# Expert-phase matmuls over packed high/low down weights, and an output phase that gathers every tile without a ring

A Trainium2 kernel in raw Bass, reviewed for correctness before it was run.

## The reference

~~~python
import numpy as np
import jax
import jax.numpy as jnp
def _softmax(x, axis=-1):
    return jax.nn.softmax(x, axis=axis)
def _gelu(x):
    return jax.nn.gelu(x, approximate=True)
def _silu(x):
    return jax.nn.silu(x)
def _sigmoid(x):
    return jax.nn.sigmoid(x)
def _layernorm(x, axis=-1, eps=1e-05):
    m = jnp.mean(x, axis=axis, keepdims=True)
    v = jnp.var(x, axis=axis, keepdims=True)
    return (x - m) / jnp.sqrt(v + eps)
def _scatter_add(tgt, idx, src, axis=0):
    return tgt.at[idx].add(src)
def _segment_sum(src, seg, n):
    return jax.ops.segment_sum(src, seg, n)
kernel_name = 'mk_adj_ffn_d1_adj_r2_2548f5'
def setup_inputs(seed: int=0):
    np.random.seed(seed)
    _w = jnp.asarray
    def _rec_inputs():
        import jax
        import jax.numpy as jnp
        _gk = jax.random.key(seed)
        x = -0.0002928 + 1 * jax.random.normal(jax.random.fold_in(_gk, 1), (8192, 128), jnp.float32)
        _w = (1.0 + jnp.arange(8192, dtype=jnp.float32)) ** (-0.5)
        _w = _w / _w.mean()
        _pij = jnp.clip(0.000488281 * _w[:, None] * _w[None, :], 0.0, 1.0)
        _a = jax.random.uniform(jax.random.fold_in(_gk, 2), (8192, 8192)) < _pij
        _a = jnp.logical_or(_a, jnp.eye(8192, dtype=bool))
        _af = _a.astype(jnp.float32)
        _af = _af * jax.random.uniform(jax.random.fold_in(_gk, 3), (8192, 8192), jnp.float32, 0.05, 6.10351e-05)
        adj = _af
        return (x, adj)
    x, adj = _rec_inputs()
    def _L0_gnn_setup():
        import jax, jax.numpy as jnp
        import numpy as np
        N_NODES = 8192
        D_FEAT = 128
        key = jax.random.key(seed)
        k1, k2, k3, k4 = jax.random.split(key, 4)
        X = jax.random.normal(k1, (N_NODES, D_FEAT), dtype=jnp.float32)
        A_hat = jax.random.uniform(k2, (N_NODES, N_NODES), dtype=jnp.float32) / N_NODES
        w = jax.random.uniform(k3, (N_NODES,), dtype=jnp.float32)
        W_agg = jax.random.normal(k4, (D_FEAT, D_FEAT), dtype=jnp.float32) / np.sqrt(D_FEAT)
        return {'X': X, 'A_hat': A_hat, 'w': w, 'W_agg': W_agg}
    _L0_gnn_all = _L0_gnn_setup()
    _L0_gnn_in = {k: v for k, v in _L0_gnn_all.items() if k in ('w', 'W_agg')}
    del _L0_gnn_all
    def _L0_ffn_setup():
        import jax, jax.numpy as jnp
        import numpy as np
        C = 128
        HID = 512
        E = 8
        TEMP = 1.0
        key = jax.random.key(seed)
        ks = jax.random.split(key, 7)
        x = jax.random.normal(ks[0], (8, 8192, C), dtype=jnp.float32)
        W1 = jax.random.normal(ks[1], (C, HID), dtype=jnp.float32) * 0.02
        b1 = jnp.zeros((HID,), dtype=jnp.float32)
        Wg = jax.random.normal(ks[2], (HID, E), dtype=jnp.float32) * 0.02
        bg = jnp.zeros((E,), dtype=jnp.float32)
        Wd = jax.random.normal(ks[3], (E, HID, C), dtype=jnp.float32) * 0.02
        bd = jnp.zeros((E, C), dtype=jnp.float32)
        return {'x': x, 'W1': W1, 'b1': b1, 'Wg': Wg, 'bg': bg, 'Wd': Wd, 'bd': bd}
    _L0_ffn_all = _L0_ffn_setup()
    _L0_ffn_in = {k: v for k, v in _L0_ffn_all.items() if k in ('W1', 'b1', 'Wg', 'bg', 'Wd', 'bd')}
    del _L0_ffn_all
    return {'x': x, 'adj': adj, 'L0_gnn_w': _L0_gnn_in['w'], 'L0_gnn_W_agg': _L0_gnn_in['W_agg'], 'L0_ffn_W1': _L0_ffn_in['W1'], 'L0_ffn_b1': _L0_ffn_in['b1'], 'L0_ffn_Wg': _L0_ffn_in['Wg'], 'L0_ffn_bg': _L0_ffn_in['bg'], 'L0_ffn_Wd': _L0_ffn_in['Wd'], 'L0_ffn_bd': _L0_ffn_in['bd']}
def reference(x, adj, L0_gnn_w, L0_gnn_W_agg, L0_ffn_W1, L0_ffn_b1, L0_ffn_Wg, L0_ffn_bg, L0_ffn_Wd, L0_ffn_bd):
    import jax
    import jax.numpy as jnp
    def _L0_gnn_ref(X, A_hat, w, W_agg):
        import jax, jax.numpy as jnp
        import numpy as np
        N_NODES = 8192
        D_FEAT = 128
        agg = jnp.matmul(jnp.matmul(A_hat, X), W_agg)
        agg = jax.nn.relu(agg)
        s = jax.nn.sigmoid(w)[:, None]
        return s * agg + (1.0 - s) * X
    def _L0_ffn_ref(x, W1, b1, Wg, bg, Wd, bd):
        import jax, jax.numpy as jnp
        import numpy as np
        C = 128
        HID = 512
        E = 8
        TEMP = 1.0
        orig_shape = x.shape
        xf = x.reshape(-1, orig_shape[-1])
        H = jax.nn.gelu(xf @ W1 + b1, approximate=False)
        probs = jax.nn.softmax((H @ Wg + bg) / TEMP, axis=-1)
        assign = jnp.argmax(probs, axis=-1)
        out = jnp.zeros_like(xf)
        for e in range(Wd.shape[0]):
            y = H @ Wd[e] + bd[e]
            sel = (assign == e)[:, None]
            out = out + jnp.where(sel, probs[:, e:e + 1] * y, 0.0)
        return out.reshape(orig_shape)
    x = x + _L0_gnn_ref(_layernorm(x, axis=-1), adj, L0_gnn_w, L0_gnn_W_agg)
    x = x + _L0_ffn_ref(_layernorm(x, axis=-1)[None], L0_ffn_W1, L0_ffn_b1, L0_ffn_Wg, L0_ffn_bg, L0_ffn_Wd, L0_ffn_bd)[0]
    return x
_drawn_inputs = setup_inputs
def setup_inputs(seed=0):
    import zlib
    import numpy as np
    out = dict(_drawn_inputs(seed))
    spreads = {'L0_ffn_b1': (0.0, 0.8), 'L0_ffn_bg': (0.0, 0.594), 'L0_ffn_bd': (0.0, 0.8)}
    factors = {'L0_ffn_W1': 6.929, 'L0_ffn_Wg': 6.729, 'L0_ffn_Wd': 8.0}
    for name, (base, spread) in spreads.items():
        noise = np.random.default_rng([zlib.crc32(name.encode()), seed]).standard_normal(out[name].shape)
        drawn = base * np.exp(spread * noise) if base else spread * noise
        out[name] = jnp.asarray(drawn.astype(out[name].dtype))
    for name, factor in factors.items():
        out[name] = (out[name] * factor).astype(out[name].dtype)
    return out
~~~

## The kernel before

This version passed the check below.

Parts that the change does not touch are left out, as marked.

~~~python
from contextlib import ExitStack
import concourse.bass as bass
from concourse import mybir
F32 = mybir.dt.float32
F32R = mybir.dt.float32r
I32 = mybir.dt.int32
ALU = mybir.AluOpType
ACT = mybir.ActivationFunctionType
AX = mybir.AxisListType
P = 128
N = 8192
C = 128
HID = 512
E = 8
BLOCK = 512
BLOCKS = N // BLOCK
TILES = N // P
TPB = BLOCK // P
JB = 2
CHUNKS = TILES // JB
RAW = 8
RING = 4
HC = HID // P
UNITS = BLOCKS
CPU = TPB // JB
WAVE = 3
EPS = 1e-5
REC = 2 * C + 8
REGION = N + P
SPARE = E
ET = TILES + E
ROWS = E * REGION + SPARE * P
GT = 4
EG = ET // GT
OUT_RING = 8
PE_XNT, PE_H, PE_LT, PE_RANK = 4, 7, 12, 15
ACT_RELU, ACT_XNT, ACT_H, ACT_LT, ACT_TANH = 2, 6, 9, 13, 15
DVE_X1, DVE_AGGR, DVE_XN, DVE_XNT, DVE_SOFT, DVE_POS = 2, 3, 5, 7, 14, 18
W_STEP = 8
def build(nc, x, adj, w, W_agg, W1, b1, Wg, bg, Wd, bd, ident, rank, before, starts, tiles, out):
    with ExitStack() as ctx:
        def sb(name, shape, dt=F32):
            return ctx.enter_context(nc.sbuf_tensor(name, shape, dt))
        def bank(name):
            return ctx.enter_context(nc.psum_tensor(name, [P, BLOCK], F32))
        def sem(name):
            return ctx.enter_context(nc.semaphore(name))
        xw_hi = sb("xw_hi", [P, TILES, C], F32R)
        xw_lo = sb("xw_lo", [P, TILES, C], F32R)
        wd_hi = sb("wd_hi", [P, HC, E * C], F32R)
        wd_lo = sb("wd_lo", [P, HC, E * C], F32R)
        w1_hi = sb("w1_hi", [P, HID], F32R)
        w1_lo = sb("w1_lo", [P, HID], F32R)
        wagg = sb("wagg", [P, C])
        wg = sb("wg", [P, HC, E])
        b1c = sb("b1c", [P, HC])
        bgb = sb("bgb", [P, E])
        bdb = sb("bdb", [P, E * C])
        idn = sb("idn", [P, P])
        rnk = sb("rnk", [P, E])
        low_ones = sb("low_ones", [P, P])
        ones = sb("ones", [P, P])
        starts_sb = sb("starts_sb", [P, E])
        run = sb("run", [P, E])
        pos = sb("pos", [P, TILES])
        inc = sb("inc", [P, E - 1])
        pos_b = sb("pos_b", [P, TPB], I32)
        pos_q = sb("pos_q", [P, OUT_RING], I32)
        turn = sb("turn", [P, 1])
        zrec = sb("zrec", [P, REC])
        wcol = sb("wcol", [P, TILES])
        s = sb("s", [P, TILES])
        mv1 = sb("mv1", [P, TILES, 2])
        rs1 = sb("rs1", [P, TILES])
        skip_a = sb("skip_a", [P, TILES])
        skip_b = sb("skip_b", [P, TILES])
        expo = sb("expo", [P, TPB])
        eps = sb("eps", [P, TPB])
        raw = sb("raw", [P, RAW, JB, BLOCK])
        a_hi = sb("a_hi", [P, RING, JB, BLOCK], F32R)
        a_lo = sb("a_lo", [P, RING, JB, BLOCK], F32R)
        xb = sb("xb", [P, 2, TPB, C])
        h_f = sb("h_f", [P, 2, BLOCK])
# ... lines 84 to 104 left out
        cnt = sb("cnt", [P, E])
        nti = sb("nti", [P, E], I32)
        nt = sb("nt", [P, E])
        cum = sb("cum", [1, 2, 2 * E])
        tvec = sb("tvec", [1, ET])
        cmp = sb("cmp", [1, ET, E])
        et = sb("et", [1, ET])
        ft = sb("ft", [1, ET])
        row0 = sb("row0", [1, ET], I32)
        ecol = sb("ecol", [1, ET], I32)
        fill = sb("fill", [1, E], I32)
        raw_flat = raw[:].rearrange("p a b c -> p (a b c)")
        recs = raw_flat[:, 0:2 * GT * REC].rearrange("p (g k c) -> p g k c", g=2, k=GT)
        o = 2 * GT * REC
        ysum = raw_flat[:, o:o + 2 * GT * C].rearrange("p (g k c) -> p g k c", g=2, k=GT)
        o += 2 * GT * C
        outs = raw_flat[:, o:o + OUT_RING * C].rearrange("p (k c) -> p k c", c=C)
        o += OUT_RING * C
        move = raw_flat[:, o:o + TILES * (E - 1)].rearrange("p (t e) -> p t e", e=E - 1)
        o += TILES * (E - 1)
        shift = raw_flat[:, o:o + TILES]
        h_hi = a_hi[:].rearrange("p a b c -> p (a b c)").rearrange("p (g h n) -> p g h n", g=2, h=HC)
        h_lo = a_lo[:].rearrange("p a b c -> p (a b c)").rearrange("p (g h n) -> p g h n", g=2, h=HC)
        table = nc.dram_tensor("records", (ROWS, REC), F32).ap()
        results = nc.dram_tensor("results", (ET * P, C), F32).ap()
        agg = bank("agg")
        tb = bank("tb")
        hb = [bank("hb0"), bank("hb1")]
        yb = [bank("yb0"), bank("yb1")]
        lb = bank("lb")
        zb = bank("zb")
        ey = [yb[0], yb[1], agg, lb]
        relu_t = tmp[:, 0, :]
        pieces = [(W1, w1_hi[:], w1_lo[:])] + [
            (Wd[h, :, u * BLOCK:(u + 1) * BLOCK], wd_hi[:, h, u * BLOCK:(u + 1) * BLOCK],
             wd_lo[:, h, u * BLOCK:(u + 1) * BLOCK])
            for h in range(HC) for u in range(2)]
        smalls = [(wcol, w), (wagg, W_agg), (idn, ident), (wg, Wg), (b1c, b1), (bgb, bg), (bdb, bd),
                  (rnk, rank), (low_ones, before), (starts_sb, starts), (run, starts), (tvec, tiles)]
        small_in = sem("small_in")
        consts_done = sem("consts_done")
        s_done = sem("s_done")
        x_in = [sem(f"x_in{i}") for i in range(2)]
        su_st = sem("su_st")
        su_mv = sem("su_mv")
        su_veps = sem("su_veps")
# ... lines 151 to 192 left out
        SOFT = 14
# ... lines 194 to 200 left out
        ex_xlo = sem("ex_xlo")
        ex_h = sem("ex_h")
        ex_gelu = sem("ex_gelu")
        ex_hhi = sem("ex_hhi")
        ex_hlo = sem("ex_hlo")
        ex_y = sem("ex_y")
        ex_bd = sem("ex_bd")
        ex_sum = sem("ex_sum")
        res_out = [sem(f"res_out{i}") for i in range(2)]
        pos_taken = sem("pos_taken")
        out_in = [sem(f"out_in{i}") for i in range(OUT_RING)]
        out_done = [sem(f"out_done{i}") for i in range(OUT_RING)]
        block = ctx.enter_context(nc.Block())
        @block.sync
        def _(sp):
            def load(B, c):
                nc.sync.dma_start(raw[:, c % RAW], adj[B, c]).then_inc(raw_in[c % RAW], 16)
            for n in range(UNITS):
                if n >= 2:
                    sp.wait_ge(su_xn, (n - 1) * TPB)
                nc.sync.dma_start(xb[:, n % 2], x[:, n]).then_inc(x_in[n % 2], 16)
                for c in range(n * CPU, (n + 1) * CPU):
                    if c >= RAW:
                        sp.wait_ge(adj_lo, c - RAW + 1)
                    load(0, c)
            sp.wait_ge(su_xn, (UNITS - 1) * TPB)
            nc.sync.dma_start(xb[:, 0], x[:, 0]).then_inc(x_in[0], 16)
            with sp.Fori(1, BLOCKS) as B:
                for c in range(CHUNKS):
                    sp.wait_ge(adj_lo, B * CHUNKS + (c - RAW + 1))
                    load(B, c)
                    if c == CHUNKS // 2:
                        sp.wait_ge(x1_done, B * TPB)
                        nc.sync.dma_start(xb[:, 0], x[:, bass.ds(B, 1)].rearrange("p a t c -> p (a t) c")
                                          ).then_inc(x_in[0], 16)
            sp.wait_ge(tab_done, 1)
            sp.wait_ge(rec_out, 16 * TILES)
            for e in range(E):
                at = sp.value_load(fill[0:1, e:e + 1], min_val=e * REGION, max_val=e * REGION + N)
                nc.sync.dma_start(table[bass.ds(at, P), :], zrec[:]).then_inc(filled, 16)
            sp.wait_ge(filled, 16 * E)
            sp.wait_ge(spare_done, 16)
            def load_tiles(g, par, first=False):
                if not first:
                    sp.wait_ge(ex_sum, g * GT + (1 - 2) * GT)
                for k in range(GT):
                    at = sp.value_load(row0[0:1, bass.ds(g * GT + k, 1)], min_val=0, max_val=ROWS - P)
                    nc.sync.dma_start(recs[:, par, k, :], table[bass.ds(at, P), :]).then_inc(rec_in[par], 16)
            for g in range(2):
                load_tiles(g, g, True)
            with sp.Fori(1, EG // 2) as i:
                for par in range(2):
                    load_tiles(i * 2 + par, par)
            def put(i, q):
                sp.wait_ge(out_in[q], i * 16 + 16)
                nc.sync.dma_start(out[bass.ds(i * OUT_RING + q, 1)].rearrange("a p c -> (a p) c"), outs[:, q, :]
                                  ).then_inc(out_done[q], 16)
            with sp.Fori(0, TILES // OUT_RING) as i:
                for q in range(OUT_RING):
                    put(i, q)
            for q in range(OUT_RING):
                sp.wait_ge(out_done[q], 16 * (TILES // OUT_RING))
        @block.gpsimd
        def _(pool):
            nc.gpsimd.memset(expo[:], -0.5).then_inc(consts_done, 1)
            nc.gpsimd.memset(eps[:], EPS).then_inc(consts_done, 1)
            nc.gpsimd.memset(ones[:], 1.0).then_inc(consts_done, 1)
            nc.gpsimd.memset(zrec[:], 0.0).then_inc(consts_done, 1)
            nc.gpsimd.memset(eq[:], 0.0).then_inc(consts_done, 1)
            nc.gpsimd.memset(rec[:], 0.0).then_inc(consts_done, 1)
            nc.gpsimd.memset(cum[:], 0.0).then_inc(consts_done, 1)
            pool.wait_ge(consts_done, 7)
            def carry(signal, value, before):
                if before is not None:
                    pool.wait_ge(turned, before)
                pool.wait_ge(signal, value)
                nc.gpsimd.tensor_tensor(turn[:], eps[:, 0:1], eps[:, 0:1], ALU.add).then_inc(turned, 1)
            for n in range(UNITS):
                t0 = n * TPB
                pool.wait_ge(su_mv, (n + 1) * TPB)
                nc.gpsimd.tensor_tensor(rs1[:, t0:t0 + TPB], mv1[:, t0:t0 + TPB, 1], eps[:], ALU.add
                                        ).then_inc(su_veps, 1)
                pool.wait_ge(su_veps, n + 1)
                nc.gpsimd.tensor_tensor(rs1[:, t0:t0 + TPB], rs1[:, t0:t0 + TPB], expo[:], ALU.pow
                                        ).then_inc(su_rstd, 1)
                m = n - W_STEP + 2
                if 0 <= m < len(pieces):
                    if m >= 2:
                        pool.wait_ge(w_lo, m - 1)
                    nc.gpsimd.dma_start(stage[:, m % 2, :], pieces[m][0]).then_inc(w_in[m % 2], 16)
            def step(b, first=False):
                pool.wait_ge(mv_done, b * TPB + TPB)
                nc.gpsimd.tensor_tensor(veps[:], mv[:, :, 1], eps[:], ALU.add).then_inc(veps_done, 1)
                pool.wait_ge(veps_done, b + 1)
                nc.gpsimd.tensor_tensor(rstd[:], veps[:], expo[:], ALU.pow).then_inc(rstd_done, 1)
                pool.wait_ge(pos_done, b + 1)
                for k in range(TPB):
                    if not first or k:
# ... lines 299 to 302 left out
            step(0, True)
            with pool.Fori(1, BLOCKS) as b:
                step(b)
            by_tile = results[:, :].rearrange("(g k p) c -> g p k c", p=P, k=GT)
            def give(g, par):
                pool.wait_ge(ex_sum, g * GT + GT)
                nc.gpsimd.dma_start(by_tile[bass.ds(g, 1)].rearrange("a p k c -> (a p) k c"), ysum[:, par, :, :]
                                    ).then_inc(res_out[par], 16)
            with pool.Fori(0, EG // 2) as i:
                give(i * 2, 0)
                give(i * 2 + 1, 1)
            for par in range(2):
                pool.wait_ge(res_out[par], 16 * (EG // 2))
            pool.wait_ge(res_pos, 1)
            def take(i, q, first=False):
                if not first:
                    pool.wait_ge(out_done[q], i * 16)
                nc.gpsimd.tensor_copy(pos_q[:, q:q + 1], pos[:, bass.ds(i * OUT_RING + q, 1)]
                                      ).then_inc(pos_taken, 1)
                carry(pos_taken, i * OUT_RING + (q + 1), i * OUT_RING + (q + BLOCKS * TPB - 1))
                nc.gpsimd.indirect_dma_start(
                    outs[:, q, :], None, results[:, :], bass.IndirectOffsetOnAxis(ap=pos_q[:, q:q + 1], axis=0)
                ).then_inc(out_in[q], 16)
            for q in range(OUT_RING):
                take(0, q, True)
            with pool.Fori(1, TILES // OUT_RING) as i:
                for q in range(OUT_RING):
                    take(i, q)
        @block.scalar
        def _(act):
            for dst, src in smalls:
                nc.scalar.dma_start(dst[:], src).then_inc(small_in, 16)
            act.wait_ge(small_in, 16 * len(smalls))
            nc.scalar.activation(s[:], wcol[:], ACT.Sigmoid).then_inc(s_done, 1)
            act.wait_ge(consts_done, 7)
            nc.scalar.dma_start(table[E * REGION:ROWS, :].rearrange("(i p) c -> p i c", p=P),
                                zrec[:].unsqueeze(1).to_broadcast([P, SPARE, REC])).then_inc(spare_done, 16)
            def split(B, c, first=False):
                act.wait_ge(raw_in[c % RAW], B * (16 * CHUNKS // RAW) + 16 * (c // RAW + 1))
                if not (first and c < RING):
                    act.wait_ge(adj_mm, B * CHUNKS + (c - RING + 1))
                nc.scalar.activation(a_hi[:, c % RING], raw[:, c % RAW], ACT.Copy).then_inc(adj_hi, 1)
            for n in range(UNITS + WAVE):
                if n >= WAVE:
                    for c in range((n - WAVE) * CPU, (n - WAVE + 1) * CPU):
                        split(0, c, True)
                if 1 <= n <= UNITS:
                    act.wait_ge(su_tr, n)
                    if n >= 3:
                        act.wait_ge(su_xw, n - 2)
                    nc.scalar.copy(tmp[:, (n - 1) % 2, :], hb[(n - 1) % 2][:]).then_inc(su_xt, 1)
                if 2 <= n <= UNITS + 1:
                    t0 = (n - 2) * TPB
                    act.wait_ge(su_xw, n - 1)
                    nc.scalar.activation(xw_hi[:, t0:t0 + TPB, :], yb[n % 2][:], ACT.Copy).then_inc(su_hi, 1)
                m = n - W_STEP
                if 0 <= m < len(pieces):
                    act.wait_ge(w_in[m % 2], 16 * (m // 2 + 1))
                    nc.scalar.activation(pieces[m][1], stage[:, m % 2, :], ACT.Copy).then_inc(w_hi, 1)
            def step(b, B):
                for c in range(CHUNKS):
                    if B is not None:
                        split(B, c)
                    if c == ACT_RELU:
                        act.wait_ge(adj_mm, b * CHUNKS + CHUNKS)
                        nc.scalar.activation(relu_t, agg[:], ACT.Relu).then_inc(relu_done, 1)
                    if c == ACT_XNT:
                        act.wait_ge(xnt_ready, b + 1)
                        nc.scalar.activation(xnt_hi[:], tb[:], ACT.Copy).then_inc(xnt_hi_done, 1)
                    if ACT_H <= c < ACT_H + HC:
                        h = c - ACT_H
                        act.wait_ge(h_ready, b * HC + (h + 1))
                        if h >= 2:
                            act.wait_ge(logit_mm, b * HC + (h - 1))
                        nc.scalar.activation(h_f[:, h % 2, :], hb[h % 2][:], ACT.Gelu,
                                             bias=b1c[:, h:h + 1]).then_inc(gelu_done, 1)
                    if c == ACT_LT:
                        act.wait_ge(logit_mm, b * HC + HC)
                        nc.scalar.copy(lct[:], lb[0:E, :]).then_inc(lt_done, 1)
                    if c == ACT_TANH:
# ... lines 383 to 388 left out
            def front(g, par):
                act.wait_ge(ex_tr, g + 1)
                nc.scalar.activation(xnt_hi[:], tb[:], ACT.Copy).then_inc(ex_xhi, 1)
                for h in range(HC):
                    act.wait_ge(ex_h, g * HC + (h + 1))
                    if h >= 2:
                        act.wait_ge(ex_hlo, g * HC + (h - 1))
                    nc.scalar.activation(h_f[:, h % 2, :], hb[h % 2][:], ACT.Gelu, bias=b1c[:, h:h + 1]
                                         ).then_inc(ex_gelu, 1)
                    act.wait_ge(ex_gelu, g * HC + (h + 1))
                    nc.scalar.activation(h_hi[:, par, h, :], h_f[:, h % 2, :], ACT.Copy).then_inc(ex_hhi, 1)
            front(0, 0)
            with act.Fori(0, EG // 2 - 1) as i:
# ... lines 402 to 405 left out
        def _(dve):
# ... lines 407 to 410 left out
            for n in range(UNITS + WAVE):
# ... lines 412 to 432 left out
                    dve.wait_ge(x_in[n % 2], 16 * (n // 2 + 1))
                    for t in range(TPB):
                        nc.vector.bn_stats(st[:, n % 2, t, :], xb[:, n % 2, t, :]).then_inc(su_st, 1)
                    for t in range(TPB):
                        dve.wait_ge(su_st, n * TPB + t + 1)
                        nc.vector.bn_aggr(mv1[:, n * TPB + t, :], st[:, n % 2, t, :]).then_inc(su_mv, 1)
                m = n - W_STEP
                if 0 <= m < len(pieces):
                    dve.wait_ge(w_hi, m + 1)
                    nc.vector.tensor_tensor(pieces[m][2], stage[:, m % 2, :], pieces[m][1].bitcast(F32),
                                            ALU.subtract).then_inc(w_lo, 1)
            dve.wait_ge(s_done, 1)
            dve.wait_ge(su_rstd, UNITS)
            steps = [0]
            def one(ins):
                steps[0] += 1
                ins.then_inc(su_skip, 1)
                dve.wait_ge(su_skip, steps[0])
            one(nc.vector.tensor_scalar(skip_a[:], s[:], -1.0, 1.0, ALU.mult, ALU.add))
            one(nc.vector.tensor_tensor(skip_a[:], skip_a[:], rs1[:], ALU.mult))
            one(nc.vector.scalar_tensor_tensor(skip_b[:], mv1[:, :, 0], -1.0, skip_a[:], ALU.mult, ALU.mult))
            one(nc.vector.tensor_scalar(skip_a[:], skip_a[:], 1.0, None, ALU.add))
            def bc(v):
                return v[:].unsqueeze(2).to_broadcast([P, TPB, E])
            def row(v):
                return v[:].unsqueeze(1).to_broadcast([P, TPB, E])
            def step(b, B, first=False):
                count = [0]
                def chained(ins, wait=True):
                    count[0] += 1
                    ins.then_inc(soft, 1)
                    if wait:
                        dve.wait_ge(soft, b * SOFT + count[0])
                for c in range(CHUNKS):
                    if c == 0:
                        dve.wait_ge(x_in[0], b * 16 + 16 * (UNITS // 2 + 1))
                        for k in range(TPB):
                            nc.vector.tensor_scalar(xb[:, 0, k, :], xb[:, 0, k, :],
                                                    skip_a[:, bass.ds(b * TPB + k, 1)],
                                                    skip_b[:, bass.ds(b * TPB + k, 1)],
                                                    ALU.mult, ALU.add).then_inc(skip_done, 1)
                    if B is not None:
                        split(B, c)
                    if c == DVE_X1:
# ... lines 477 to 479 left out
                        for k in range(TPB):
                            if k == 0:
                                dve.wait_ge(skip_done, b * TPB + TPB)
                            nc.vector.scalar_tensor_tensor(
                                rec[:, k, 0:C], tb[:, k * C:(k + 1) * C], s[:, bass.ds(b * TPB + k, 1)],
                                xb[:, 0, k, :], ALU.mult, ALU.add).then_inc(x1_done, 1)
                        for k in range(TPB):
                            dve.wait_ge(x1_done, b * TPB + (k + 1))
# ... lines 488 to 502 left out
                    if c == DVE_SOFT:
# ... lines 504 to 521 left out
                        chained(nc.vector.reciprocal(rec[:, :, 2 * C:2 * C + 1].rearrange("p a b -> p (a b)"),
                                                     sm[:]), wait=False)
                    if c == DVE_POS:
                        dve.wait_ge(rank_ready, b + 1)
# ... lines 526 to 531 left out
                        nc.vector.tensor_copy(pos_b[:], pf[:]).then_inc(pos_done, 1)
                        nc.vector.tensor_copy(pos[:, bass.ds(b * TPB, TPB)], pf[:]).then_inc(pos_kept, 1)
            step(0, 1, True)
            with dve.Fori(1, BLOCKS - 1) as b:
                step(b, b + 1)
            step(BLOCKS - 1, None)
            n_tab = [0]
            def made(ins):
                n_tab[0] += 1
                ins.then_inc(tab, 1)
# ... lines 542 to 547 left out
            made(nc.vector.tensor_tensor(cnt[:], run[:], starts_sb[:], ALU.subtract))
            made(nc.vector.tensor_scalar(nti[:], cnt[:], float(P - 1), None, ALU.add))
            made(nc.vector.tensor_scalar(nti[:], nti[:], P.bit_length() - 1, None, ALU.logical_shift_right))
            made(nc.vector.tensor_copy(nt[:], nti[:]))
            made(nc.vector.tensor_copy(cum[:, 0, E:2 * E], nt[0:1, :]))
            for i, d in enumerate((1, 2, 4)):
                made(nc.vector.tensor_tensor(cum[:, (i + 1) % 2, E:2 * E], cum[:, i % 2, E:2 * E],
                                             cum[:, i % 2, E - d:2 * E - d], ALU.add))
            made(nc.vector.tensor_tensor(cmp[:], over_e(tvec[:]), over_t(cum[:, 1, E:2 * E]), ALU.is_ge))
            made(nc.vector.tensor_reduce(et[:], cmp[:], AX.X, ALU.add))
            made(nc.vector.tensor_tensor(cmp[:], cmp[:], over_t(nt[0:1, :]), ALU.mult))
            made(nc.vector.tensor_reduce(ft[:], cmp[:], AX.X, ALU.add))
            made(nc.vector.tensor_tensor(ft[:], tvec[:], ft[:], ALU.subtract))
            made(nc.vector.tensor_scalar(ecol[:], et[:], float(E - 1), float(C), ALU.min, ALU.mult))
            made(nc.vector.tensor_scalar(et[:], et[:], float(REGION), None, ALU.mult))
            nc.vector.scalar_tensor_tensor(row0[:], ft[:], float(P), et[:], ALU.mult, ALU.add
                                           ).then_inc(tab_done, 1)
            made(nc.vector.tensor_scalar(inc[:], nt[:, 0:E - 1], float(P), float(REGION), ALU.mult, ALU.subtract))
            at_or_after = (starts_sb[:, 1:E].unsqueeze(1).to_broadcast([P, TILES, E - 1]))
            made(nc.vector.tensor_tensor(move[:], pos[:].unsqueeze(2).to_broadcast([P, TILES, E - 1]),
                                         at_or_after, ALU.is_ge))
            made(nc.vector.tensor_tensor(move[:], move[:], inc[:].unsqueeze(1).to_broadcast([P, TILES, E - 1]),
                                         ALU.mult))
            made(nc.vector.tensor_reduce(shift[:], move[:], AX.X, ALU.add))
            nc.vector.tensor_tensor(pos[:], pos[:], shift[:], ALU.add).then_inc(res_pos, 1)
            dve.wait_ge(tab_done, 1)
            def experts(g, par, front, back, oldest=False):
                if front:
                    dve.wait_ge(ex_xhi, g + 1)
                    nc.vector.tensor_tensor(xnt_lo[:], tb[:], xnt_hi[:].bitcast(F32), ALU.subtract
                                            ).then_inc(ex_xlo, 1)
                old = 1 - par
                for k in range(GT):
                    if back:
                        i = (g - 1) * GT + k
                        if k == 0 and not oldest:
                            dve.wait_ge(res_out[old], ((g - 1) // 2 if isinstance(g, int) else half(g, old)) * 16)
                        at = dve.value_load(ecol[0:1, bass.ds(i, 1)], min_val=0, max_val=(E - 1) * C)
                        dve.wait_ge(ex_y, (g - 1) * GT + (k + 1))
                        nc.vector.tensor_tensor(ysum[:, old, k, :], ey[k][:, 0:C],
                                                bdb[:, bass.ds(at, C)], ALU.add).then_inc(ex_bd, 1)
                        dve.wait_ge(ex_bd, (g - 1) * GT + (k + 1))
                        nc.vector.scalar_tensor_tensor(ysum[:, old, k, :], ysum[:, old, k, :],
                                                       recs[:, old, k, 2 * C:2 * C + 1], recs[:, old, k, 0:C],
                                                       ALU.mult, ALU.add).then_inc(ex_sum, 1)
                    if front:
                        dve.wait_ge(ex_hhi, g * HC + (k + 1))
                        nc.vector.tensor_tensor(h_lo[:, par, k, :], h_f[:, k % 2, :],
                                                h_hi[:, par, k, :].bitcast(F32), ALU.subtract
                                                ).then_inc(ex_hlo, 1)
            experts(0, 0, True, False)
            experts(1, 1, True, True, True)
            experts(2, 0, True, True, True)
            with dve.Fori(1, EG // 2 - 1) as i:
                experts_i = i
                half = lambda g, old: experts_i
# ... lines 604 to 608 left out
        def _(pe):
            def products(B, c):
                pe.wait_ge(adj_lo, B * CHUNKS + (c + 1))
                for q in range(JB):
                    j = c * JB + q
                    for n, (wt, a) in enumerate(((xw_hi, a_hi), (xw_hi, a_lo), (xw_lo, a_hi))):
                        mm = nc.tensor.matmul(agg[:], wt[:, j, :], a[:, c % RING, q, :],
                                              start=(j == 0 and n == 0), stop=(j == TILES - 1 and n == 2))
                mm.then_inc(adj_mm, 1)
            pe.wait_ge(small_in, 16 * len(smalls))
            for n in range(UNITS + WAVE):
                if 1 <= n <= UNITS:
                    v = n - 1
                    pe.wait_ge(su_xn, n * TPB)
                    if n >= 3:
                        pe.wait_ge(su_xt, n - 2)
                    for t in range(TPB):
                        mm = nc.tensor.transpose(hb[v % 2][:, t * P:(t + 1) * P],
                                                 h_f[:, v % 2, t * C:(t + 1) * C], idn[:])
                    mm.then_inc(su_tr, 1)
                if 2 <= n <= UNITS + 1:
                    v = n - 2
                    pe.wait_ge(su_xt, v + 1)
                    if v >= 2:
                        pe.wait_ge(su_lo, v - 1)
                    for t in range(TPB):
                        mm = nc.tensor.matmul(yb[v % 2][:, t * C:(t + 1) * C], tmp[:, v % 2, t * P:(t + 1) * P],
                                              wagg[:], start=True, stop=True)
                    mm.then_inc(su_xw, 1)
                if n >= WAVE:
                    pe.wait_ge(su_lo, n - WAVE + 1)
                    for c in range((n - WAVE) * CPU, (n - WAVE + 1) * CPU):
                        products(0, c)
            pe.wait_ge(w_lo, len(pieces))
            def router(b, h):
                pe.wait_ge(gelu_done, b * HC + (h + 1))
                nc.tensor.matmul(lb[0:E, :], wg[:, h, :], h_f[:, h % 2, :], start=(h == 0),
                                 stop=(h == HC - 1)).then_inc(logit_mm, 1)
            def step(b, B):
                pe.wait_ge(relu_done, b + 1)
                for k in range(TPB):
                    t = nc.tensor.transpose(tb[:, k * P:(k + 1) * P], relu_t[:, k * P:(k + 1) * P], idn[:])
                t.then_inc(x1t_ready, 1)
                for c in range(CHUNKS):
                    if B is not None:
                        products(B, c)
                    if c == PE_XNT:
                        for k in range(TPB):
                            pe.wait_ge(xn_done, b * TPB + (k + 1))
                            t = nc.tensor.transpose(tb[:, k * P:(k + 1) * P], rec[:, k, C:2 * C], idn[:])
                        t.then_inc(xnt_ready, 1)
                    if PE_H <= c < PE_H + HC:
                        h = c - PE_H
                        if h == 0:
                            pe.wait_ge(xnt_lo_done, b + 1)
                        if h >= 2:
                            pe.wait_ge(gelu_done, b * HC + (h - 1))
                        for n, (wt, a) in enumerate(((w1_hi, xnt_hi), (w1_hi, xnt_lo), (w1_lo, xnt_hi))):
                            mm = nc.tensor.matmul(hb[h % 2][:], wt[:, h * P:(h + 1) * P], a[:],
                                                  start=(n == 0), stop=(n == 2))
                        mm.then_inc(h_ready, 1)
                    if PE_H < c <= PE_H + HC:
                        router(b, c - PE_H - 1)
                    if c == PE_LT:
                        pe.wait_ge(lt_done, b + 1)
                        for k in range(TPB):
                            t = nc.tensor.matmul(tb[:, k * E:(k + 1) * E], lct[:, k * P:(k + 1) * P],
                                                 idn[0:E, 0:E], start=True, stop=True)
                        t.then_inc(logits_ready, 1)
                    if c == PE_RANK:
                        pe.wait_ge(eq_done, b + 1)
                        flat = eq[:].rearrange("p k e -> p (k e)")
                        zeros = eq[:, TPB:TPB + 1, :].to_broadcast([P, TPB + 1, E])
# ... lines 682 to 687 left out
                        mm = nc.tensor.matmul(zb[:, 0:(TPB + 1) * E], low_ones[:], flat, start=False, stop=True)
                        mm.then_inc(rank_ready, 1)
            step(0, 1)
            with pe.Fori(1, BLOCKS - 1) as b:
                step(b, b + 1)
            step(BLOCKS - 1, None)
            pe.wait_ge(tab_done, 1)
            def experts(g, par, front, back, oldest=False):
                old = 1 - par
                if front:
                    pe.wait_ge(rec_in[par], (g // 2 if isinstance(g, int) else pair[0] + (1 - par)) * (16 * GT) + 16 * GT)
                    if not (isinstance(g, int) and g == 0):
                        pe.wait_ge(ex_xlo, g)
                    for k in range(GT):
                        mm = nc.tensor.transpose(tb[:, k * P:(k + 1) * P], recs[:, par, k, C:2 * C], idn[:])
                    mm.then_inc(ex_tr, 1)
                for k in range(GT):
                    if back:
                        if k == 0:
                            pe.wait_ge(ex_hlo, g * HC)
                        if not oldest:
                            pe.wait_ge(ex_bd, (g - 2) * GT + (k + 1))
                        at = pe.value_load(ecol[0:1, bass.ds((g - 1) * GT + k, 1)], min_val=0,
                                           max_val=(E - 1) * C)
                        for h in range(HC):
                            for n, (a, wt) in enumerate(((h_hi, wd_hi), (h_lo, wd_hi), (h_hi, wd_lo))):
                                mm = nc.tensor.matmul(ey[k][:, 0:C],
                                                      a[:, old, h, k * P:(k + 1) * P],
                                                      wt[:, h, bass.ds(at, C)],
                                                      start=(h == 0 and n == 0), stop=(h == HC - 1 and n == 2))
                        mm.then_inc(ex_y, 1)
                    if front:
                        h = k
                        if h == 0:
                            pe.wait_ge(ex_xlo, g + 1)
                        if h >= 2:
                            pe.wait_ge(ex_gelu, g * HC + (h - 1))
                        for n, (wt, a) in enumerate(((w1_hi, xnt_hi), (w1_hi, xnt_lo), (w1_lo, xnt_hi))):
                            mm = nc.tensor.matmul(hb[h % 2][:], wt[:, h * P:(h + 1) * P], a[:],
                                                  start=(n == 0), stop=(n == 2))
                        mm.then_inc(ex_h, 1)
            pair = [0]
            experts(0, 0, True, False)
            experts(1, 1, True, True, True)
            experts(2, 0, True, True)
# ... lines 733 to 738 left out
def kernel(x, adj, L0_gnn_w, L0_gnn_W_agg, L0_ffn_W1, L0_ffn_b1, L0_ffn_Wg, L0_ffn_bg, L0_ffn_Wd, L0_ffn_bd):
# ... lines 740 to 762 left out
    args = [nc.dram_tensor(k, v.shape, F32, kind="ExternalInput").ap() for k, v in arrays.items()]
    out = nc.dram_tensor("out_x", (TILES, P, C), F32, kind="ExternalOutput").ap()
# ... lines 765 to 769 left out
~~~

## The change

The change stores the high and low parts of each expert's down weights side by side in one tensor. One 256-column product with `h_hi` and one with `h_lo` then replace three 128-column products, and the Vector engine adds the two halves. The output phase drops its eight-slot ring. Row positions are written once as integers in `pos_i`, 64 gathers go out back to back into the whole of the free `raw` buffer, and the Sync queue stores four tiles at a time.

~~~diff
--- before.py
+++ after.py
@@ -31,9 +31,9 @@
 ET = TILES + E
 ROWS = E * REGION + SPARE * P
 GT = 4
 EG = ET // GT
-OUT_RING = 8
+OUT_AT_ONCE = 4
 PE_XNT, PE_H, PE_LT, PE_RANK = 4, 7, 12, 15
 ACT_RELU, ACT_XNT, ACT_H, ACT_LT, ACT_TANH = 2, 6, 9, 13, 15
 DVE_X1, DVE_AGGR, DVE_XN, DVE_XNT, DVE_SOFT, DVE_POS = 2, 3, 5, 7, 14, 18
 W_STEP = 8
@@ -46,10 +46,9 @@
         def sem(name):
             return ctx.enter_context(nc.semaphore(name))
         xw_hi = sb("xw_hi", [P, TILES, C], F32R)
         xw_lo = sb("xw_lo", [P, TILES, C], F32R)
-        wd_hi = sb("wd_hi", [P, HC, E * C], F32R)
-        wd_lo = sb("wd_lo", [P, HC, E * C], F32R)
+        wd = sb("wd", [P, HC, E, 2, C], F32R)
         w1_hi = sb("w1_hi", [P, HID], F32R)
         w1_lo = sb("w1_lo", [P, HID], F32R)
         wagg = sb("wagg", [P, C])
         wg = sb("wg", [P, HC, E])
@@ -64,9 +63,9 @@
         run = sb("run", [P, E])
         pos = sb("pos", [P, TILES])
         inc = sb("inc", [P, E - 1])
         pos_b = sb("pos_b", [P, TPB], I32)
-        pos_q = sb("pos_q", [P, OUT_RING], I32)
+        pos_i = sb("pos_i", [P, TILES], I32)
         turn = sb("turn", [P, 1])
         zrec = sb("zrec", [P, REC])
         wcol = sb("wcol", [P, TILES])
         s = sb("s", [P, TILES])
@@ -111,16 +110,16 @@
         et = sb("et", [1, ET])
         ft = sb("ft", [1, ET])
         row0 = sb("row0", [1, ET], I32)
         ecol = sb("ecol", [1, ET], I32)
+        wcols = sb("wcols", [1, ET], I32)
         fill = sb("fill", [1, E], I32)
         raw_flat = raw[:].rearrange("p a b c -> p (a b c)")
         recs = raw_flat[:, 0:2 * GT * REC].rearrange("p (g k c) -> p g k c", g=2, k=GT)
         o = 2 * GT * REC
         ysum = raw_flat[:, o:o + 2 * GT * C].rearrange("p (g k c) -> p g k c", g=2, k=GT)
         o += 2 * GT * C
-        outs = raw_flat[:, o:o + OUT_RING * C].rearrange("p (k c) -> p k c", c=C)
-        o += OUT_RING * C
+        outs = raw_flat.rearrange("p (k c) -> p k c", c=C)
         move = raw_flat[:, o:o + TILES * (E - 1)].rearrange("p (t e) -> p t e", e=E - 1)
         o += TILES * (E - 1)
         shift = raw_flat[:, o:o + TILES]
         h_hi = a_hi[:].rearrange("p a b c -> p (a b c)").rearrange("p (g h n) -> p g h n", g=2, h=HC)
@@ -135,11 +134,14 @@
         zb = bank("zb")
         ey = [yb[0], yb[1], agg, lb]
         relu_t = tmp[:, 0, :]
         pieces = [(W1, w1_hi[:], w1_lo[:])] + [
-            (Wd[h, :, u * BLOCK:(u + 1) * BLOCK], wd_hi[:, h, u * BLOCK:(u + 1) * BLOCK],
-             wd_lo[:, h, u * BLOCK:(u + 1) * BLOCK])
-            for h in range(HC) for u in range(2)]
+            (Wd[h, :, u * BLOCK:(u + 1) * BLOCK], wd[:, h, u * BLOCK // C:(u + 1) * BLOCK // C, 0, :],
+             wd[:, h, u * BLOCK // C:(u + 1) * BLOCK // C, 1, :])
+            for h in range(HC) for u in range(E * C // BLOCK)]
+        def like(v, m):
+            return v if m == 0 else v.rearrange("p (e c) -> p e c", c=C)
+        wd_flat = wd[:].rearrange("p h e s c -> p h (e s c)")
         smalls = [(wcol, w), (wagg, W_agg), (idn, ident), (wg, Wg), (b1c, b1), (bgb, bg), (bdb, bd),
                   (rnk, rank), (low_ones, before), (starts_sb, starts), (run, starts), (tvec, tiles)]
         small_in = sem("small_in")
         consts_done = sem("consts_done")
@@ -206,11 +208,10 @@
         ex_y = sem("ex_y")
         ex_bd = sem("ex_bd")
         ex_sum = sem("ex_sum")
         res_out = [sem(f"res_out{i}") for i in range(2)]
-        pos_taken = sem("pos_taken")
-        out_in = [sem(f"out_in{i}") for i in range(OUT_RING)]
-        out_done = [sem(f"out_done{i}") for i in range(OUT_RING)]
+        out_in = [sem(f"out_in{i}") for i in range(TILES // OUT_AT_ONCE)]
+        out_done = sem("out_done")
         block = ctx.enter_context(nc.Block())
         @block.sync
         def _(sp):
             def load(B, c):
@@ -250,17 +251,14 @@
                 load_tiles(g, g, True)
             with sp.Fori(1, EG // 2) as i:
                 for par in range(2):
                     load_tiles(i * 2 + par, par)
-            def put(i, q):
-                sp.wait_ge(out_in[q], i * 16 + 16)
-                nc.sync.dma_start(out[bass.ds(i * OUT_RING + q, 1)].rearrange("a p c -> (a p) c"), outs[:, q, :]
-                                  ).then_inc(out_done[q], 16)
-            with sp.Fori(0, TILES // OUT_RING) as i:
-                for q in range(OUT_RING):
-                    put(i, q)
-            for q in range(OUT_RING):
-                sp.wait_ge(out_done[q], 16 * (TILES // OUT_RING))
+            by_group = out.rearrange("(g k) p c -> g p k c", k=OUT_AT_ONCE)
+            for g in range(TILES // OUT_AT_ONCE):
+                sp.wait_ge(out_in[g], 16 * OUT_AT_ONCE)
+                nc.sync.dma_start(by_group[g], outs[:, g * OUT_AT_ONCE:(g + 1) * OUT_AT_ONCE, :]
+                                  ).then_inc(out_done, 16)
+            sp.wait_ge(out_done, 16 * (TILES // OUT_AT_ONCE))
         @block.gpsimd
         def _(pool):
             nc.gpsimd.memset(expo[:], -0.5).then_inc(consts_done, 1)
             nc.gpsimd.memset(eps[:], EPS).then_inc(consts_done, 1)
@@ -313,22 +311,12 @@
                 give(i * 2 + 1, 1)
             for par in range(2):
                 pool.wait_ge(res_out[par], 16 * (EG // 2))
             pool.wait_ge(res_pos, 1)
-            def take(i, q, first=False):
-                if not first:
-                    pool.wait_ge(out_done[q], i * 16)
-                nc.gpsimd.tensor_copy(pos_q[:, q:q + 1], pos[:, bass.ds(i * OUT_RING + q, 1)]
-                                      ).then_inc(pos_taken, 1)
-                carry(pos_taken, i * OUT_RING + (q + 1), i * OUT_RING + (q + BLOCKS * TPB - 1))
+            for t in range(TILES):
                 nc.gpsimd.indirect_dma_start(
-                    outs[:, q, :], None, results[:, :], bass.IndirectOffsetOnAxis(ap=pos_q[:, q:q + 1], axis=0)
-                ).then_inc(out_in[q], 16)
-            for q in range(OUT_RING):
-                take(0, q, True)
-            with pool.Fori(1, TILES // OUT_RING) as i:
-                for q in range(OUT_RING):
-                    take(i, q)
+                    outs[:, t, :], None, results[:, :], bass.IndirectOffsetOnAxis(ap=pos_i[:, t:t + 1], axis=0)
+                ).then_inc(out_in[t // OUT_AT_ONCE], 16)
         @block.scalar
         def _(act):
             for dst, src in smalls:
                 nc.scalar.dma_start(dst[:], src).then_inc(small_in, 16)
@@ -357,9 +345,9 @@
                     nc.scalar.activation(xw_hi[:, t0:t0 + TPB, :], yb[n % 2][:], ACT.Copy).then_inc(su_hi, 1)
                 m = n - W_STEP
                 if 0 <= m < len(pieces):
                     act.wait_ge(w_in[m % 2], 16 * (m // 2 + 1))
-                    nc.scalar.activation(pieces[m][1], stage[:, m % 2, :], ACT.Copy).then_inc(w_hi, 1)
+                    nc.scalar.activation(pieces[m][1], like(stage[:, m % 2, :], m), ACT.Copy).then_inc(w_hi, 1)
             def step(b, B):
                 for c in range(CHUNKS):
                     if B is not None:
                         split(B, c)
@@ -438,9 +426,9 @@
                         nc.vector.bn_aggr(mv1[:, n * TPB + t, :], st[:, n % 2, t, :]).then_inc(su_mv, 1)
                 m = n - W_STEP
                 if 0 <= m < len(pieces):
                     dve.wait_ge(w_hi, m + 1)
-                    nc.vector.tensor_tensor(pieces[m][2], stage[:, m % 2, :], pieces[m][1].bitcast(F32),
+                    nc.vector.tensor_tensor(pieces[m][2], like(stage[:, m % 2, :], m), pieces[m][1].bitcast(F32),
                                             ALU.subtract).then_inc(w_lo, 1)
             dve.wait_ge(s_done, 1)
             dve.wait_ge(su_rstd, UNITS)
             steps = [0]
@@ -558,8 +546,9 @@
             made(nc.vector.tensor_tensor(cmp[:], cmp[:], over_t(nt[0:1, :]), ALU.mult))
             made(nc.vector.tensor_reduce(ft[:], cmp[:], AX.X, ALU.add))
             made(nc.vector.tensor_tensor(ft[:], tvec[:], ft[:], ALU.subtract))
             made(nc.vector.tensor_scalar(ecol[:], et[:], float(E - 1), float(C), ALU.min, ALU.mult))
+            made(nc.vector.tensor_scalar(wcols[:], et[:], float(E - 1), float(2 * C), ALU.min, ALU.mult))
             made(nc.vector.tensor_scalar(et[:], et[:], float(REGION), None, ALU.mult))
             nc.vector.scalar_tensor_tensor(row0[:], ft[:], float(P), et[:], ALU.mult, ALU.add
                                            ).then_inc(tab_done, 1)
             made(nc.vector.tensor_scalar(inc[:], nt[:, 0:E - 1], float(P), float(REGION), ALU.mult, ALU.subtract))
@@ -568,9 +557,9 @@
                                          at_or_after, ALU.is_ge))
             made(nc.vector.tensor_tensor(move[:], move[:], inc[:].unsqueeze(1).to_broadcast([P, TILES, E - 1]),
                                          ALU.mult))
             made(nc.vector.tensor_reduce(shift[:], move[:], AX.X, ALU.add))
-            nc.vector.tensor_tensor(pos[:], pos[:], shift[:], ALU.add).then_inc(res_pos, 1)
+            nc.vector.tensor_tensor(pos_i[:], pos[:], shift[:], ALU.add).then_inc(res_pos, 1)
             dve.wait_ge(tab_done, 1)
             def experts(g, par, front, back, oldest=False):
                 if front:
                     dve.wait_ge(ex_xhi, g + 1)
@@ -585,9 +574,12 @@
                         at = dve.value_load(ecol[0:1, bass.ds(i, 1)], min_val=0, max_val=(E - 1) * C)
                         dve.wait_ge(ex_y, (g - 1) * GT + (k + 1))
                         nc.vector.tensor_tensor(ysum[:, old, k, :], ey[k][:, 0:C],
                                                 bdb[:, bass.ds(at, C)], ALU.add).then_inc(ex_bd, 1)
-                        dve.wait_ge(ex_bd, (g - 1) * GT + (k + 1))
+                        dve.wait_ge(ex_bd, (g - 1) * (2 * GT) + (2 * k + 1))
+                        nc.vector.tensor_tensor(ysum[:, old, k, :], ysum[:, old, k, :], ey[k][:, C:2 * C],
+                                                ALU.add).then_inc(ex_bd, 1)
+                        dve.wait_ge(ex_bd, (g - 1) * (2 * GT) + (2 * k + 2))
                         nc.vector.scalar_tensor_tensor(ysum[:, old, k, :], ysum[:, old, k, :],
                                                        recs[:, old, k, 2 * C:2 * C + 1], recs[:, old, k, 0:C],
                                                        ALU.mult, ALU.add).then_inc(ex_sum, 1)
                     if front:
@@ -705,17 +697,16 @@
                     if back:
                         if k == 0:
                             pe.wait_ge(ex_hlo, g * HC)
                         if not oldest:
-                            pe.wait_ge(ex_bd, (g - 2) * GT + (k + 1))
-                        at = pe.value_load(ecol[0:1, bass.ds((g - 1) * GT + k, 1)], min_val=0,
-                                           max_val=(E - 1) * C)
+                            pe.wait_ge(ex_bd, (g - 2) * (2 * GT) + (2 * k + 2))
+                        at = pe.value_load(wcols[0:1, bass.ds((g - 1) * GT + k, 1)], min_val=0,
+                                           max_val=(E - 1) * 2 * C)
                         for h in range(HC):
-                            for n, (a, wt) in enumerate(((h_hi, wd_hi), (h_lo, wd_hi), (h_hi, wd_lo))):
-                                mm = nc.tensor.matmul(ey[k][:, 0:C],
-                                                      a[:, old, h, k * P:(k + 1) * P],
-                                                      wt[:, h, bass.ds(at, C)],
-                                                      start=(h == 0 and n == 0), stop=(h == HC - 1 and n == 2))
+                            for n, a in enumerate((h_hi, h_lo)):
+                                mm = nc.tensor.matmul(ey[k][:, 0:2 * C], a[:, old, h, k * P:(k + 1) * P],
+                                                      wd_flat[:, h, bass.ds(at, 2 * C)],
+                                                      start=(h == 0 and n == 0), stop=(h == HC - 1 and n == 1))
                         mm.then_inc(ex_y, 1)
                     if front:
                         h = k
                         if h == 0:
~~~

## The check

The check is the build for the chip, then a run in the instruction-level simulator with its race detector on. The run must end, and the outputs must be finite and agree with the reference within bounds. The ways it can end:

A. it passes
B. a data race: two accesses to the same memory (SBUF, PSUM or DRAM) that nothing orders, a PSUM bank conflict among them
C. a semaphore race: a wait that different increments can meet, or an increment or clear that is not ordered with a wait and can change what the wait sees
D. deadlock or hang: instructions wait on each other for ever, whether the build finds the cycle, the simulator stops, or the run times out
E. NaN or inf turns up in an output or on the way
F. wrong values: finite, but they differ from the reference by more than the check allows
G. a read of memory that was never written or still holds another tile's data, or an access out of bounds
H. the build refuses the kernel: no space, an operand or instruction that the hardware rules do not allow, or a check of the builder such as low-precision accumulation
I. the chip stops the program with an error

## The review, before the run

**Reuse of `raw` by `outs` (highest risk).** `raw_flat` holds 8·2·512 = 8192 floats, exactly 64·128. So `outs` now lies over `recs` (0–2112), `ysum` (2112–3136), `move` (3136–3584) and `shift` (3584–3648).
- `ysum`: Pool waits `res_out[par]` at 16·9 for both parities, so every store out of `ysum` has landed.
- `recs`: those stores each followed a wait on `ex_sum`, the last at 72. All Vector reads of `recs` are therefore done, and the PE transposes lie upstream through `ex_tr`, `ex_h` and `ex_y`. The loads into `recs` are ordered by `rec_in` along the same chain.
- `move` and `shift`: the last reader of `shift` is the instruction that raises `res_pos`, the last reader of `move` comes before it on the Vector engine, and Pool waits for `res_pos`.
- Adjacency chunks in the upper half: the reads raise `adj_hi` and `adj_lo`, which PE needs before the products that everything later depends on.

**Gathers.** All 64 follow `pool.wait_ge(res_pos, 1)` in Pool program order, and `pos_i` is never rewritten, so the `pos_taken`/`carry` handshake has nothing left to guard. Destinations are disjoint, and `results` is only read by then. A constant wait followed directly by an indirect DMA appears to be used already in `step(0, True)`, though part of that body is not shown.

**Output semaphores.** Each `out_in[g]` gets four increments of 16 and is awaited only at 64. `out_done` gets sixteen and is awaited only at 256. The Trainium skill's DMA page warns that an intermediate count does not say which transfer landed; only full totals are awaited here. The number of semaphores is unchanged: 1+8+8 before, 16+1 now.

**Integer positions.** `pos_i` takes an fp32 add into I32, as `row0` already does. The values are whole numbers, equal to those formerly copied into `pos_q`.

**Weight layout.** The slice `u*BLOCK//C:(u+1)*BLOCK//C` gives experts 4u to 4u+3. Destination and `like(stage…)` are both [P, 4, 128]. In `wd_flat`, expert e starts at 256·e with high first, then low. `wcols` is min(et, 7)·256, at most 1792, and 1792+256 = 2048 is the row length. It is computed before `et` is scaled and before `tab_done`, which PE waits for. The Vector engine keeps `ecol` for `bdb`.

**Matmul group.** There are eight products per tile; `start` is on the first and `stop` on (h=3, n=1). 256 fp32 columns stay inside one 2 KiB bank, the limit on the Trainium skill's PSUM page, and each `ey[k]` has its own bank.

**`ex_bd` counts.** It now rises twice per tile. After tile (G, k) it is 8G+2k+2. The Vector engine waits for 8(g−1)+2k+1 and then 2k+2. PE, before overwriting `ey[k]` for group g−1, waits for 8(g−2)+2k+2, the second read of the previous tenant. At g=2, k=0 that is 2, which is correct. The second add waits on no other engine, so no new wait cycle appears. `ex_y` and `ex_sum` keep their old counts.

**Numerics.** The second half sums (h_hi+h_lo)·wd_lo, so the result gains the low·low term. Routing does not change.

**Store shape.** `by_group[g]` is [P, 4, C] and matches the `outs` slice.

**Space.** `wd` is as large as the two tensors it replaces. `pos_i` adds 224 bytes per partition and `wcols` 288. The visible tensors, plus a guess for the omitted lines, come to about 205 KiB against roughly 208 KiB usable, so this probably fits but cannot be confirmed from the text shown.

**Least trusted.** The output phase deserves least trust: a full overlay of `raw` with 64 software-generated gathers queued without throttling. The ordering closes on the waits above. What remains is the SBUF margin and any builder or queue limit the code does not show.

Chances: A 0.86, B 0.03, C 0.01, D 0.02, E 0.005, F 0.02, G 0.01, H 0.04, I 0.005.

Forecast: A.

## The result

The version passed the check.

## Why

The run passed. No earlier failing try and no run with a part left out is shown, so the slips named below are reasoned from the code and not run.

**`outs` over all of `raw`.** `raw` holds 8·2·512 = 8192 floats per partition, which is 64·128, so the 64 gathered tiles fill it exactly and cover `recs`, `ysum`, `move` and `shift`.
- Pool first waits `pool.wait_ge(res_out[par], 16 * (EG // 2))`, which is 144 for each parity. Every store out of `ysum` into `results` has then landed.
- Each of those stores followed `pool.wait_ge(ex_sum, g * GT + GT)`, the last at 72, so the last reads of `recs` are over.
- `pool.wait_ge(res_pos, 1)` covers `shift`, `move` and the write of `pos_i`.

Without the `res_out` waits, gathers could read rows of `results` not yet written.

**`ex_bd`, now two increments per tile.** After group G, tile k, it has reached 8G+2k+2.
- PE waits `(g - 2) * (2 * GT) + (2 * k + 2)` before it overwrites `ey[k]`. At g=2, k=0 that is 2, which is the second add of group 0's tile 0.
- The old count `(g - 2) * GT + (k + 1)` would give 1 there, which by itself does not cover the Vector engine's read of `ey[0][:, C:2 * C]`. In this code `pe.wait_ge(ex_hlo, g * HC)` covers that read as well: on the Vector engine the last `h_lo` of group g−1 comes after its waits for all the adds of group g−2.
- The Vector engine waits for 2k+1 and then 2k+2 past 8(g−1). With the old count, the final `scalar_tensor_tensor` at k=0 of the first group would need only 1, and no semaphore wait would hold it until the second add into the same `ysum` tile had finished.

**No new wait cycle.** On the Vector engine, the wait on `ex_y` for a tile stands before its two adds, and the second add waits only on the engine's own `ex_bd`. PE's wait at trip g is for adds that the Vector engine makes after the `ex_y` PE raised one trip earlier.

**Two column indices.** `wd_flat` has 256 columns per expert and `bdb` has 128, so PE reads `wcols` (at most 7·256 = 1792, with 1792+256 = 2048 the row length) and the Vector engine reads `ecol`. Using `ecol` for `wd_flat` would start expert 1 at column 128, the low half of expert 0. `wcols` is made before `et` is multiplied by `REGION` and before `tab_done`; after the scaling, the `min` would turn every nonzero expert into 7.

**Sums.** The first 128 columns collect (h_hi + h_lo)·wd_hi and the second 128 collect (h_hi + h_lo)·wd_lo. Apart from fp32 rounding, their sum is the old result plus the low·low term. One `start` and one `stop` bracket eight products, and 256 fp32 columns take half a bank.

**Output semaphores.** Each `out_in[g]` belongs to four gathers and is awaited at 64, its full total. `out_done` is awaited only at 256, after sixteen stores. A single gather semaphore awaited at 64·(g+1) could be filled by later gathers while one of an earlier group was still in flight.

The evidence does not settle how much SBUF is left over, nor what the left-out lines contain, such as the wait that may stand inside `made` and the PE tail. It also does not say whether the change is faster.

## On a chip

The old ring let at most eight gathers be outstanding, while the new loop issues 64 from Pool with no wait between them. The Trainium skill's "Debugging Trainium Hangs" lists too many descriptors for the SBUF carveout on the Pool queue as a cause of hangs. Nothing shown says how close these gathers come to that limit on a chip; not run.

## The review in hindsight

The forecast was right. Two steps decided it. The first was the size of the overlay, 8192 = 64·128, followed by a walk through each earlier tenant of `raw` to the wait that retires it: `res_out` for `ysum`, `ex_sum` for `recs`, `res_pos` for `shift`. The second was recounting `ex_bd` as "After tile (G, k) it is 8G+2k+2" and testing PE's wait at g=2, k=0. The review did not note that PE's wait on `ex_hlo` already implies that order.

The review also noticed that `wcols` is computed before `et` is scaled, and that `ecol` stays with the Vector engine for `bdb`.

Two places rested on less. The removal of `carry` was accepted partly because a similar sequence "appears to be used already in `step(0, True)`", whose body is partly left out. The firmer ground is that `pos_i` is written by a single instruction that raises `res_pos` and is never rewritten. The SBUF total included a guess for lines left out, and the review said so; the build settled that it fits.

## What to carry to other kernels

When one tile's work gains a second instruction on the same semaphore, recompute every wait on it, on all engines, and test the first trip with real numbers. When a buffer is laid over a whole region, list every earlier tenant and name the wait that retires its last access, including stores still reading it. When several DMAs share a semaphore, check that every wait on it is for the full total of everything that can have incremented it when the wait is met, apart from DMAs issued only after a wait for that count. When two operands of different width are indexed by the same choice, check that each has its own offset.
